# A change to a kernel

A Trainium2 kernel in Tile. Each change is traced through the code before it is run; then its result is given, and at the end why.

## The inputs

The reference program's inputs, by name, type and shape:

~~~text
x: float32 [64, 32, 256]
ctx_512: float32 [64, 257, 128]
L0_xattn_Wq: float32 [256, 1024]
L0_xattn_Wk: float32 [128, 1024]
L0_xattn_Wv: float32 [128, 1024]
L0_xattn_Wo: float32 [1024, 256]
L0_xattn_bo: float32 [256]
L0_attn_Wq: float32 [256, 256]
L0_attn_bq: float32 [256]
L0_attn_Wk: float32 [256, 256]
L0_attn_bk: float32 [256]
L0_attn_Wv: float32 [256, 256]
L0_attn_bv: float32 [256]
L0_attn_Wo: float32 [256, 256]
L0_attn_bo: float32 [256]
L0_attn_nrope_freq: float32 [1]
L0_ffn_Wr: float32 [8, 256]
L0_ffn_br: float32 [8]
L0_ffn_Wl1: float32 [8, 256, 1024]
L0_ffn_bl1: float32 [8, 1024]
L0_ffn_Wl2: float32 [8, 512, 256]
L0_ffn_bl2: float32 [8, 256]
L0_ffn_biases_N: float32 [8]
~~~

## The kernel

This version passes the check below.

~~~python
import math
from contextlib import ExitStack
import concourse.bass as bass
import concourse.tile as tile
from concourse import mybir
from concourse.masks import make_identity
from concourse._compat import with_exitstack
FP = mybir.dt.float32
U32 = mybir.dt.uint32
AF = mybir.ActivationFunctionType
ALU = mybir.AluOpType
AX = mybir.AxisListType
PSUM = bass.MemoryType.PSUM
P = 128
D = 256
TOK = 2048
NT = TOK // P
SEQ = 32
NB = 64
KVD = 128
M = 257
MC = 2
ML = MC * P
XH = 16
HD = 64
AH = 4
NE = 8
HID = 512
CAP = TOK
RW = D + NE + 1
NBK = (2 * TOK) // P + NE - 1
W1LEN = 2 * 2 * HID + 8
W2LEN = 5 * D
EARLY = 6
LATE = NBK - EARLY
LANES = 3
LIKELY = (34 - EARLY, 36 - EARLY)
EPS = 1e-5
BASE = 10000.0
MIN_L = 1.0 - 17 / 100.0
SDT_L = (BASE - MIN_L * BASE) * 2.0
FAR = 64
ANGLE = 2.0 * math.pi / (SEQ - 1)
QK_SCALE = HD**-0.5
@with_exitstack
def block_kernel(
    ctx: ExitStack,
    tc: tile.TileContext,
    x: bass.AP,
    ctx_t: bass.AP,
    ctx_a: bass.AP,
    ctx_last: bass.AP,
    xwq: bass.AP,
    xwk_t: bass.AP,
    xwv: bass.AP,
    xwo: bass.AP,
    xbo: bass.AP,
    awqkv: bass.AP,
    abqkv: bass.AP,
    awo: bass.AP,
    abo: bass.AP,
    freq: bass.AP,
    wr_t: bass.AP,
    br: bass.AP,
    bias_n: bass.AP,
    wall1: bass.AP,
    wall2: bass.AP,
    out: bass.AP,
):
    nc = tc.nc
    SP = mybir.EngineType.SP
    ctx.enter_context(tc.manual_schedule(engines={SP, mybir.EngineType.PE}))
    const = ctx.enter_context(tc.tile_pool(name="const", bufs=1))
    ps = ctx.enter_context(tc.tile_pool(name="ps", bufs=3, space=PSUM))
    ident = const.tile([P, P], FP, name="ident")
    make_identity(nc, ident)
    minus_half = const.tile([P, 1], FP, name="minus_half")
    nc.gpsimd.memset(minus_half, -0.5)
    zero = const.tile([P, 1], FP, name="zero")
    nc.gpsimd.memset(zero, 0.0)
    expert_id = const.tile([P, NE], FP, name="expert_id")
    nc.gpsimd.iota(
        expert_id, [[1, NE]], base=0, channel_multiplier=0, allow_small_or_imprecise_dtypes=True
    )
    def load(dst, src):
        nc.sync.dma_start(out=dst, in_=src)
    xs = {}
    xbo_bc = const.tile([P, D], FP, name="xbo_bc")
    xwq_sb = const.tile([P, 2, XH * HD], FP, name="xwq_sb")
    xwk_sb = const.tile([P, XH // 2, KVD], FP, name="xwk_sb")
    xwv_sb = const.tile([P, XH * HD], FP, name="xwv_sb")
    xwo_sb = const.tile([P, XH // 2, D], FP, name="xwo_sb")
    last_sb = const.tile([P, NB], FP, name="last_sb")
    def pool(name, bufs):
        return ctx.enter_context(tc.tile_pool(name=name, bufs=bufs))
    kvp = pool("kv", 2)
    xrp = pool("xr", 8)
    def load_tokens(t):
        xs[t] = xrp.tile([P, D], FP, tag="x", name=f"x{t}")
        load(xs[t], x[t * P : (t + 1) * P, :])
    def load_context(t):
        kv = kvp.tile([P, W1LEN], FP, tag="kv", name=f"kv{t}")
        kvT = kv[:, : 4 * M].rearrange("p (b m) -> p b m", b=4)
        kvA = kv[:, 4 * M : 4 * M + 4 * ML].rearrange("p (b c d) -> p b c d", b=4, c=MC)
        load(kvT, ctx_t[:, 4 * t : 4 * t + 4, :])
        load(kvA, ctx_a[:, 4 * t : 4 * t + 4, :, :])
        return kvT, kvA
    base = const.tile([P, 1], FP, name="base")
    for t in range(2):
        load_tokens(t)
    for i in range(4):
        w = slice(4 * HD * i, 4 * HD * (i + 1))
        load(xwq_sb[:, :, w], xwq[:, w].rearrange("(c p) k -> p c k", p=P))
        load(xwk_sb[:, 2 * i : 2 * i + 2, :], xwk_t[w, :].rearrange("(c p) k -> p c k", p=P))
    context0 = load_context(0)
    load(xwv_sb, xwv)
    load(last_sb, ctx_last)
    load(xwo_sb, xwo.rearrange("(c p) k -> p c k", p=P))
    for t in range(2, 4):
        load_tokens(t)
    load(xbo_bc, xbo.partition_broadcast(P))
    awqkv_sb = const.tile([P, 2, 3 * D], FP, name="awqkv_sb")
    awo_sb = const.tile([P, 2, D], FP, name="awo_sb")
    abqkv_bc = const.tile([P, 3 * D], FP, name="abqkv_bc")
    abo_bc = const.tile([P, D], FP, name="abo_bc")
    wr_sb = const.tile([P, 2, NE], FP, name="wr_sb")
    br_bc = const.tile([P, NE], FP, name="br_bc")
    bn_bc = const.tile([P, NE], FP, name="bn_bc")
    load(awqkv_sb, awqkv.rearrange("(c p) k -> p c k", p=P))
    load(abqkv_bc, abqkv.partition_broadcast(P))
    load(awo_sb, awo.rearrange("(c p) k -> p c k", p=P))
    load(abo_bc, abo.partition_broadcast(P))
    load(wr_sb, wr_t.rearrange("(c p) k -> p c k", p=P))
    load(br_bc, br.partition_broadcast(P))
    load(bn_bc, bias_n.partition_broadcast(P))
    cos = const.tile([P, 1, 16], FP, name="cos")
    sin = const.tile([P, 1, 16], FP, name="sin")
    routed = tc.dram_tile([NE * CAP, RW], FP, name="routed")
    qp = pool("q", 2)
    pp = pool("p", 2)
    ptp = pool("pt", 2)
    wk = pool("wk", 2)
    sm = pool("sm", 4)
    xp = pool("xp", 3)
    tb = pool("tb", 1)
    def bank(shape, name):
        return ps.tile([P] + shape, FP, tag="a", name=name)
    def normed(t, name, xn=None, pinned=False):
        st = sm.tile([P, 6], FP, tag="st", name=f"st{name}{t}")
        mv = sm.tile([P, 2], FP, tag="mv", name=f"mv{name}{t}")
        first = nc.vector.bn_stats(st, xs[t])
        if pinned:
            tc.keep_in_program_order(first)
        nc.vector.bn_aggr(mv, st)
        ve = sm.tile([P, 1], FP, tag="ve", name=f"ve{name}{t}")
        nc.vector.tensor_scalar(ve, mv[:, 1:2], EPS, None, ALU.add)
        rstd = sm.tile([P, 1], FP, tag="rstd", name=f"rstd{name}{t}")
        nc.gpsimd.tensor_tensor(rstd, ve, minus_half, ALU.pow)
        if xn is None:
            xn = wk.tile([P, D], FP, tag="xn", name=f"xn{name}{t}")
        nc.vector.tensor_scalar(xn, xs[t], mv[:, 0:1], rstd, ALU.subtract, ALU.mult)
        return xn
    def transposed(dst, src, n, name):
        pt = bank([n, P], f"tr{name}")
        for k in range(n):
            nc.tensor.transpose(pt[:, k, :], src[:, k * P : (k + 1) * P], ident)
        nc.scalar.copy(dst, pt)
    u_last = tc.dram_tile([4, NB * 4, D], FP, name="u_last")
    def last_rows():
        v_last = wk.tile([P, XH // 2, NB], FP, tag="v_last", bufs=1, name="v_last")
        pv = bank([XH // 2, NB], "pv")
        for m in range(XH // 2):
            nc.tensor.matmul(
                pv[:, m, :], xwv_sb[:, m * P : (m + 1) * P], last_sb, start=True, stop=True
            )
        nc.scalar.copy(v_last, pv)
        yield
        u_all = wk.tile([P, XH, 4, SEQ], FP, tag="cT", name="u_all")
        u_all = u_all.rearrange("p (a h) b n -> p a (h b n)", a=2)
        u_sb = [u_all[:, par, :].rearrange("p (m d) -> p m d", d=D) for par in range(2)]
        for half in range(2):
            pu = [bank([2, D], f"pu{half}_{par}") for par in range(2)]
            for i in range(2):
                for mm in range(2):
                    m = 4 * half + 2 * i + mm
                    for par in range(2):
                        r = par * HD
                        nc.tensor.matmul(
                            pu[par][mm * NB : (mm + 1) * NB, i, :],
                            v_last[r : r + HD, m, :],
                            xwo_sb[r : r + HD, m, :],
                            start=True,
                            stop=True,
                        )
            nc.vector.tensor_copy(u_sb[0][:, 2 * half : 2 * half + 2, :], pu[0])
            nc.scalar.copy(u_sb[1][:, 2 * half : 2 * half + 2, :], pu[1])
            yield
        for h4 in range(4):
            r = h4 // 2 * NB
            load(
                u_last[h4].rearrange("(s g) d -> s g d", g=4),
                u_sb[h4 % 2][r : r + NB, :, :],
            )
    def load_last(t):
        for h4 in range(4):
            load(
                u_ring[t % 3][h4 * 32 : h4 * 32 + 16, :],
                u_last[h4, 16 * t : 16 * t + 16, :],
            )
    queries = {}
    def cross_queries(c):
        xqT = wk.tile([P, 2, 2 * P], FP, tag="xqT", name=f"xqT{c}")
        xns = [normed(2 * c + j, "q", pinned=(c == 1)) for j in range(2)]
        yield
        for j in range(2):
            transposed(xqT[:, :, j * P : (j + 1) * P], xns[j], 2, f"q{2 * c + j}")
        qh = wk.tile([P, XH // 2, 2 * P], FP, tag="qh", bufs=1, name=f"qh{c}")
        q = qp.tile([P, 8, XH, SEQ], FP, tag="q", name=f"q{c}")
        queries[c] = q
        def of_heads(i):
            pq = [bank([2, 8, SEQ], f"pq{c}_{i}_{par}") for par in range(2)]
            for mm in range(2):
                m = 2 * i + mm
                for par in range(2):
                    r = par * HD
                    nc.tensor.matmul(
                        pq[par][:, mm, :, :].rearrange("p b n -> p (b n)"),
                        xwk_sb[r : r + HD, m, :],
                        qh[r : r + HD, m, :],
                        start=True,
                        stop=True,
                    )
            for par in range(2):
                dst = q[:, :, 4 * i + par : 4 * i + par + 3 : 2, :]
                dst = dst.rearrange("p b h n -> p h b n")
                if par:
                    nc.scalar.copy(dst, pq[par])
                else:
                    nc.vector.tensor_copy(dst, pq[par])
        for i in range(4):
            yield
            pq = bank([2, 2 * P], f"pqh{c}_{i}")
            for mm in range(2):
                m = 2 * i + mm
                for k in range(2):
                    nc.tensor.matmul(
                        pq[:, mm, :],
                        xwq_sb[:, k, m * P : (m + 1) * P],
                        xqT[:, k, :],
                        start=(k == 0),
                        stop=(k == 1),
                    )
            nc.scalar.mul(qh[:, 2 * i : 2 * i + 2, :], pq, QK_SCALE)
            if i:
                yield
                of_heads(i - 1)
        yield
        of_heads(3)
    def cross_probs(t, b, kvT):
        qb = queries[t // 2][:, 4 * (t % 2) + b, :, :].rearrange("p h n -> p (h n)")
        sums = sm.tile([P, 4], FP, tag="sums", name=f"sums{t}_{b}")
        inv = sm.tile([P, 4], FP, tag="inv", name=f"inv{t}_{b}")
        pr = pp.tile([P, 4, M], FP, tag="pr", name=f"pr{t}_{b}")
        probs[t, b] = pr
        for g in range(4):
            s = ps.tile([P, M], FP, tag="s", name=f"s{t}_{b}_{g}")
            nc.tensor.matmul(
                s, qb[:, g * P : (g + 1) * P], kvT[:, b, :], start=True, stop=True
            )
            nmx = sm.tile([P, 1], FP, tag="nmx", name=f"nmx{t}_{b}_{g}")
            nc.vector.tensor_reduce(nmx, s, AX.X, ALU.max, negate=True)
            nc.scalar.activation(
                pr[:, g, :], s, AF.Exp, bias=nmx, accum_out=sums[:, g : g + 1]
            )
            if g % 2:
                two = slice(g - 1, g + 1)
                nc.vector.reciprocal(inv[:, two], sums[:, two])
                for i in (g - 1, g):
                    nc.vector.tensor_scalar(
                        pr[:, i, :ML], pr[:, i, :ML], inv[:, i : i + 1], None, ALU.mult
                    )
            if g < 3:
                yield
        last = p_last[t % 2][b]
        nc.vector.tensor_tensor(last[:, 4 * b : 4 * b + 4], pr[:, :, ML], inv, ALU.mult)
    def probs_transposed(t, b, j, pr, pts):
        tp = ps.tile([P, 4 * P], FP, tag="t", bufs=2, name=f"tp{t}_{b}_{j}")
        for g in range(4):
            nc.tensor.transpose(
                tp[:, g * P : (g + 1) * P], pr[:, g, j * P : (j + 1) * P], ident
            )
        pt = ptp.tile([P, 4 * P], FP, tag=f"pt{j}", name=f"pt{t}_{b}_{j}")
        nc.scalar.copy(pt, tp)
        pts.append(pt)
    def cross_mix(t, b, pts, kvA, cT):
        pa = bank([4 * P], f"pa{t}_{b}")
        for j in range(MC):
            nc.tensor.matmul(
                pa, kvA[:, b, j, :], pts[j], start=(j == 0), stop=(j == MC - 1)
            )
        nc.scalar.copy(cT[:, :, b, :], pa.rearrange("p (h n) -> p h n", n=SEQ))
    def cross_output(t, cT, lastT, ut):
        xb = wk.tile([P, D], FP, tag="xb", name=f"xb{t}")
        nc.gpsimd.tensor_tensor(xb, xs[t], xbo_bc, ALU.add)
        ov = wk.tile([P, XH // 2, P], FP, tag="ov", bufs=1, name=f"ov{t}")
        for half in range(2):
            pv = bank([4, P], f"pov{t}_{half}")
            for i in range(4):
                m = 4 * half + i
                for par in range(2):
                    h = 2 * m + par
                    nc.tensor.matmul(
                        pv[par * HD : (par + 1) * HD, i, :],
                        xwv_sb[:, h * HD : (h + 1) * HD],
                        cT[:, h, :, :].rearrange("p b n -> p (b n)"),
                        start=True,
                        stop=True,
                    )
            if half:
                nc.scalar.copy(ov[:, 4:, :], pv)
            else:
                nc.vector.tensor_copy(ov[:, :4, :], pv)
        yield
        po = bank([D], f"po{t}")
        nc.tensor.matmul(
            po, lastT.rearrange("p b n -> p (b n)"), ut, start=True, stop=False
        )
        for m in range(XH // 2):
            nc.tensor.matmul(
                po, ov[:, m, :], xwo_sb[:, m, :], start=False, stop=(m == XH // 2 - 1)
            )
            if m == 3:
                yield
        nc.vector.tensor_tensor(xs[t], po, xb, ALU.add)
    def self_attention(t, xn):
        xaT = wk.tile([P, 2, P], FP, tag="xaT", name=f"xaT{t}")
        transposed(xaT, xn, 2, f"s{t}")
        yield
        qkv = wk.tile([P, 3 * D], FP, tag="qkv", name=f"qkv{t}")
        for lo, hi in ((0, 512), (512, 768)):
            pq = bank([hi - lo], f"pqkv{t}_{lo}")
            for k in range(2):
                nc.tensor.matmul(
                    pq, xaT[:, k, :], awqkv_sb[:, k, lo:hi], start=(k == 0), stop=(k == 1)
                )
            nc.vector.tensor_tensor(qkv[:, lo:hi], pq, abqkv_bc[:, lo:hi], ALU.add)
        yield
        heads = qkv[:, : 2 * D].rearrange("p (h d) -> p h d", d=HD)
        x1, x2 = heads[:, :, 32:48], heads[:, :, 48:64]
        cb, sb = cos.to_broadcast([P, 2 * AH, 16]), sin.to_broadcast([P, 2 * AH, 16])
        x1s = wk.tile([P, 2 * AH, 16], FP, tag="x1s", name=f"x1s{t}")
        x2s = wk.tile([P, 2 * AH, 16], FP, tag="x2s", name=f"x2s{t}")
        tc.keep_in_program_order(nc.vector.tensor_tensor(x1s, x1, sb, ALU.mult))
        nc.vector.tensor_tensor(x2s, x2, sb, ALU.mult)
        nc.vector.tensor_tensor(x1, x1, cb, ALU.mult)
        nc.vector.tensor_tensor(x2, x2, cb, ALU.mult)
        nc.vector.tensor_tensor(x1, x1, x2s, ALU.subtract)
        nc.vector.tensor_tensor(x2, x2, x1s, ALU.add)
        yield
        qkT = wk.tile([P, 4, P], FP, tag="qkT", name=f"qkT{t}")
        transposed(qkT, qkv, 4, f"qk{t}")
        yield
        sc = wk.tile([P, 2, 2, SEQ], FP, tag="sc", name=f"sc{t}")
        mx = sm.tile([P, 2, 2, 1], FP, tag="amx", name=f"amx{t}")
        for par in range(2):
            pss = bank([2, SEQ], f"pss{t}_{par}")
            r = par * HD
            for hh in range(2):
                for b in range(4):
                    nc.tensor.matmul(
                        pss[b * SEQ : (b + 1) * SEQ, hh, :],
                        qkT[r : r + HD, hh, b * SEQ : (b + 1) * SEQ],
                        qkT[r : r + HD, 2 + hh, b * SEQ : (b + 1) * SEQ],
                        start=True,
                        stop=True,
                    )
            nc.vector.tensor_reduce(mx[:, par, :, :], pss, AX.X, ALU.max)
            nc.vector.tensor_tensor(
                sc[:, par, :, :],
                pss,
                mx[:, par, :, :].to_broadcast([P, 2, SEQ]),
                ALU.subtract,
            )
        scf = sc.rearrange("p a h s -> p (a h) s")
        pr = wk.tile([P, AH, SEQ], FP, tag="apr", name=f"apr{t}")
        nc.scalar.activation(pr, scf, AF.Exp, bias=zero, scale=QK_SCALE)
        sums = sm.tile([P, AH, 1], FP, tag="asums", name=f"asums{t}")
        nc.vector.tensor_reduce(sums, pr, AX.X, ALU.add)
        inv = sm.tile([P, AH, 1], FP, tag="ainv", name=f"ainv{t}")
        nc.vector.reciprocal(inv, sums)
        nc.vector.tensor_tensor(pr, pr, inv.to_broadcast([P, AH, SEQ]), ALU.mult)
        dg = diag[t % 2]
        for b in range(4):
            r = slice(b * SEQ, (b + 1) * SEQ)
            nc.vector.transpose(dg[r, :, r], pr[r, :, :])
        yield
        pot = bank([2, P], f"pot{t}")
        for h in range(AH):
            par, hh = h % 2, h // 2
            nc.tensor.matmul(
                pot[par * HD : (par + 1) * HD, hh, :],
                qkv[:, 2 * D + h * HD : 2 * D + (h + 1) * HD],
                dg[:, par * 2 + hh, :],
                start=True,
                stop=True,
            )
        oT = wk.tile([P, 2, P], FP, tag="oT", name=f"oT{t}")
        nc.scalar.copy(oT, pot)
        yield
        xb = wk.tile([P, D], FP, tag="xb", name=f"axb{t}")
        nc.gpsimd.tensor_tensor(xb, xs[t], abo_bc, ALU.add)
        po = bank([D], f"apo{t}")
        for k in range(2):
            nc.tensor.matmul(po, oT[:, k, :], awo_sb[:, k, :], start=(k == 0), stop=(k == 1))
        nc.vector.tensor_tensor(xs[t], po, xb, ALU.add)
        queue = nc.sync if t < NT - 2 else nc.gpsimd
        queue.dma_start(out=out[t * P : (t + 1) * P, :], in_=xs[t])
    def route(t, xr):
        nc.gpsimd.tensor_copy(xr[:, RW - 1 : RW], token[:, t : t + 1])
        xT = wk.tile([P, 2, P], FP, tag="xrT", name=f"xrT{t}")
        transposed(xT, xr, 2, f"r{t}")
        yield
        pr = bank([NE], f"pr{t}")
        for k in range(2):
            nc.tensor.matmul(pr, xT[:, k, :], wr_sb[:, k, :], start=(k == 0), stop=(k == 1))
        sc = sm.tile([P, NE], FP, tag="rsc", name=f"rsc{t}")
        nc.vector.tensor_tensor(sc, pr, br_bc, ALU.add)
        sel = sm.tile([P, NE], FP, tag="rsel", name=f"rsel{t}")
        nc.vector.tensor_tensor(sel, sc, bn_bc, ALU.add)
        top = sm.tile([P, 8], FP, tag="rtop", name=f"rtop{t}")
        nc.vector.max(top, sel)
        idx = sm.tile([P, 8], U32, tag="ridx", name=f"ridx{t}")
        nc.vector.max_index(idx, top, sel)
        idf = sm.tile([P, 2, 1], FP, tag="ridf", name=f"ridf{t}")
        nc.vector.tensor_copy(idf[:, :, 0], idx[:, 0:2])
        two = sm.tile([P, 2, NE], FP, tag="rtwo", name=f"rtwo{t}")
        nc.vector.tensor_tensor(
            two, expert_id2, idf.to_broadcast([P, 2, NE]), ALU.is_equal
        )
        both = sm.tile([P, NE], FP, tag="rboth", name=f"rboth{t}")
        nc.vector.tensor_tensor(both, two[:, 0, :], two[:, 1, :], ALU.add)
        nmx = sm.tile([P, 1], FP, tag="rnmx", name=f"rnmx{t}")
        nc.vector.tensor_reduce(nmx, sc, AX.X, ALU.max, negate=True)
        ex = sm.tile([P, NE], FP, tag="rex", name=f"rex{t}")
        nc.scalar.activation(ex, sc, AF.Exp, bias=nmx)
        nc.vector.tensor_tensor(ex, ex, both, ALU.mult)
        tot = sm.tile([P, 1], FP, tag="rtot", name=f"rtot{t}")
        nc.vector.tensor_reduce(tot, ex, AX.X, ALU.add)
        inv = sm.tile([P, 1], FP, tag="rinv", name=f"rinv{t}")
        nc.vector.reciprocal(inv, tot)
        ew = xr[:, D : D + NE]
        nc.vector.tensor_scalar(ew, ex, inv, None, ALU.mult)
        yield
        pk = bank([NE], f"pk{t}")
        nc.tensor.matmul(pk, before, both, start=True, stop=False)
        nc.tensor.matmul(pk, ones, seen, start=False, stop=True)
        at = sm.tile([P, 1, NE], FP, tag="rat", name=f"rat{t}")
        nc.vector.tensor_tensor(at[:, 0, :], pk, region[:, 0, :], ALU.add)
        nc.vector.tensor_tensor(seen, seen, both, ALU.add)
        nc.vector.tensor_tensor(two, two, at.to_broadcast([P, 2, NE]), ALU.mult)
        slot = sm.tile([P, 2], FP, tag="rslot", name=f"rslot{t}")
        nc.vector.tensor_reduce(slot, two, AX.X, ALU.add)
        slots = sm.tile([P, 2], U32, tag="rslots", name=f"rslots{t}")
        nc.vector.tensor_copy(slots, slot)
        for k in range(2):
            nc.gpsimd.indirect_dma_start(
                out=routed[:, :],
                out_offset=bass.IndirectOffsetOnAxis(ap=slots[:, k : k + 1], axis=0),
                in_=xr,
                in_offset=None,
            )
    def rest(t, cT, lastT, ut):
        yield from cross_output(t, cT, lastT, ut)
        xn = normed(t, "s")
        yield
        yield from self_attention(t, xn)
        xr = wk.tile([P, RW], FP, tag="xr", name=f"xr{t}")
        normed(t, "r", xr[:, 0:D])
        yield
        yield from route(t, xr)
    def small(shape, name, dt=FP):
        return tb.tile([P] + shape, dt, name=name)
    def counted(name):
        pc = bank([NE], f"pc_{name}")
        nc.tensor.matmul(pc, ones, seen, start=True, stop=True)
        count = small([1, NE], f"count_{name}")
        nc.vector.tensor_copy(count[:, 0, :], pc)
        return count
    def in_blocks(count, more, name):
        rounded = small([NE], f"rounded_{name}", U32)
        nc.vector.tensor_scalar(rounded, count[:, 0, :], float(more), None, ALU.add)
        whole = small([NE], f"whole_{name}", U32)
        nc.vector.tensor_scalar(whole, rounded, 7, None, ALU.logical_shift_right)
        blocks = small([1, NE], f"blocks_{name}")
        nc.vector.tensor_copy(blocks[:, 0, :], whole)
        return blocks
    def up_to(blocks, name):
        by = tb.tile([P, NE, NE], FP, tag="up_to", name=f"up_to_by_{name}")
        nc.vector.tensor_tensor(by, upto, blocks.to_broadcast([P, NE, NE]), ALU.mult)
        last = small([1, NE], f"up_to_{name}")
        nc.vector.tensor_reduce(last[:, 0, :], by, AX.X, ALU.add)
        return last
    def over_blocks(op, a, b, name):
        n = max(a.shape[1], b.shape[1])
        by = tb.tile([P, n, NE], FP, tag="by", bufs=2, name=f"{name}_by")
        nc.vector.tensor_tensor(by, a, b, op)
        total = small([n, 1], name)
        nc.vector.tensor_reduce(total, by, AX.X, ALU.add)
        return by, total
    lanes = []
    def lane_of_queries(i):
        flat = qp.tile([P, 8, XH, SEQ], FP, tag="q", name=f"lane{i}")
        flat = flat.rearrange("p a h n -> p (a h n)")
        lanes.append((flat[:, :W1LEN], flat[:, W1LEN : W1LEN + W2LEN]))
    def number(meta, k, b, most):
        return nc.values_load(
            meta[0:1, k, b : b + 1],
            engines=[SP],
            min_val=0,
            max_val=most,
            skip_runtime_bounds_check_because="formed from counts that bound it",
        )
    class Blocks:
        def __init__(self, name, n, lane):
            self.name, self.n, self.lane = name, n, lane
            self.meta = small([3, n], f"meta_{name}", U32)
            self.mine = small([n, NE], f"mine_{name}")
            self.gate = small([n], f"gate_{name}")
            self.to = small([n], f"to_{name}", U32)
            self.valid = self.spare = None
            self.xgs, self.xTs, self.ps, self.gs, self.experts = {}, {}, {}, {}, {}
        def gathered(self, b):
            xg = xp.tile([P, RW], FP, tag="xg", bufs=5, name=f"xg_{self.name}{b}")
            at = number(self.meta, 0, b, NE * CAP - P)
            nc.sync.dma_start(out=xg, in_=routed[bass.ds(at, P), :])
            self.xgs[b] = xg
        def weights(self, b, layers, sure=False):
            if b not in self.experts:
                e = number(self.meta, 1, b, NE - 1)
                self.experts[b] = e, {} if sure else {"cond": number(self.meta, 2, b, 1) > 0}
            e, cond = self.experts[b]
            for i in layers:
                nc.sync.dma_start(
                    out=lanes[self.lane(b)][i], in_=(wall1, wall2)[i][bass.ds(e * P, P), :], **cond
                )
        def prepared(self, b):
            xg = self.xgs.pop(b)
            pt = bank([2, P], f"pxT_{self.name}{b}")
            for k in range(2):
                nc.tensor.transpose(pt[:, k, :], xg[:, k * P : (k + 1) * P], ident)
            xT = xp.tile([P, 2, P], FP, tag="bxT", bufs=2, name=f"bxT_{self.name}{b}")
            nc.scalar.copy(xT, pt)
            self.xTs[b] = xT
            gates = xp.tile([P, NE], FP, tag="gates", name=f"gates_{self.name}{b}")
            nc.vector.tensor_tensor(gates, xg[:, D : D + NE], self.mine[:, b, :], ALU.mult)
            one = slice(b, b + 1)
            nc.vector.tensor_reduce(self.gate[:, one], gates, AX.X, ALU.add)
            if self.valid is None:
                nc.vector.tensor_copy(self.to[:, one], xg[:, RW - 1 : RW])
            else:
                nc.vector.scalar_tensor_tensor(
                    self.to[:, one], xg[:, RW - 1 : RW], self.valid[:, one],
                    self.spare[:, one], ALU.mult, ALU.add,
                )
        def first_half(self, b):
            self.ps[b] = [
                ps.tile([P, 4, P], FP, tag="s", name=f"pa_{self.name}{b}"),
                ps.tile([P, 4, P], FP, tag="t", bufs=2, name=f"pb_{self.name}{b}"),
            ]
            self.of_half(b, 0)
        def of_half(self, b, half):
            w, _ = lanes[self.lane(b)]
            for j in range(4):
                for k in range(2):
                    lo = k * 2 * HID + (half * 4 + j) * P
                    nc.tensor.matmul(
                        self.ps[b][half][:, j, :], w[:, lo : lo + P], self.xTs[b][:, k, :],
                        start=(k == 0), stop=(k == 1),
                    )
        def second_half(self, b):
            self.of_half(b, 1)
            w, _ = lanes[self.lane(b)]
            pa, pb = self.ps.pop(b)
            del self.xTs[b]
            bias = 4 * HID
            sa = ptp.tile([P, 4 * P], FP, tag="pt0", name=f"sa_{self.name}{b}")
            g = ptp.tile([P, 4 * P], FP, tag="pt1", name=f"g_{self.name}{b}")
            for j in range(4):
                nc.scalar.activation(
                    sa[:, j * P : (j + 1) * P], pa[:, j, :], AF.Silu,
                    bias=w[:, bias + j : bias + j + 1],
                )
            for j in range(4):
                nc.vector.scalar_tensor_tensor(
                    g[:, j * P : (j + 1) * P], pb[:, j, :],
                    w[:, bias + 4 + j : bias + 5 + j], sa[:, j * P : (j + 1) * P],
                    ALU.add, ALU.mult,
                )
            self.gs[b] = g
        def combined(self, b):
            _, w = lanes[self.lane(b)]
            g = self.gs.pop(b)
            py = bank([D], f"py_{self.name}{b}")
            for j in range(4):
                nc.tensor.matmul(
                    py, g[:, j * P : (j + 1) * P], w[:, j * D : (j + 1) * D],
                    start=(j == 0), stop=(j == 3),
                )
            y = xp.tile([P, D], FP, tag="y", bufs=4, name=f"y_{self.name}{b}")
            nc.vector.tensor_tensor(y, py, w[:, 4 * D :], ALU.add)
            nc.vector.tensor_scalar(y, y, self.gate[:, b : b + 1], None, ALU.mult)
            nc.gpsimd.indirect_dma_start(
                out=out[:, :],
                out_offset=bass.IndirectOffsetOnAxis(ap=self.to[:, b : b + 1], axis=0),
                in_=y,
                in_offset=None,
                compute_op=ALU.add,
            )
    def early_blocks():
        bl = Blocks("early", EARLY, lambda b: b % 2)
        count = counted("early")
        full = in_blocks(count, 0, "early")
        last = up_to(full, "early")
        wide = [P, EARLY, NE]
        blk = early.rearrange("p a (l o) -> p (a l) o", o=1)
        past, eb = over_blocks(
            ALU.is_ge, blk.to_broadcast(wide), last.to_broadcast(wide), "eb_early"
        )
        _, begin = over_blocks(ALU.mult, past, full.to_broadcast(wide), "begin_early")
        nc.vector.tensor_tensor(bl.mine, early_expert, eb.to_broadcast(wide), ALU.is_equal)
        first = small([EARLY], "first_early")
        nc.vector.tensor_tensor(first, blk[:, :, 0], begin[:, :, 0], ALU.subtract)
        nc.vector.tensor_scalar(first, first, float(P), None, ALU.mult)
        ebf = eb[:, :, 0]
        nc.vector.scalar_tensor_tensor(
            bl.meta[:, 0, :], ebf, float(CAP), first, ALU.mult, ALU.add
        )
        nc.vector.tensor_copy(bl.meta[:, 1, :], ebf)
        nc.vector.tensor_tensor(bl.meta[:, 2, 2:], ebf[:, 2:], ebf[:, :-2], ALU.not_equal)
        done = small([1, NE], "done")
        nc.vector.tensor_tensor(done, full, last, ALU.subtract)
        nc.vector.tensor_scalar(done, done, float(EARLY), 0.0, ALU.add, ALU.max)
        nc.vector.tensor_tensor(done, done, full, ALU.min)
        return bl, done
    def late_blocks(done):
        bl = Blocks("late", LATE, lambda b: (b + 2) % LANES)
        count = counted("late")
        nb = in_blocks(count, P - 1, "late")
        nc.vector.tensor_tensor(nb, nb, done, ALU.subtract)
        nc.vector.tensor_scalar(nb[:, 0, 0:1], nb[:, 0, 0:1], 1.0, None, ALU.max)
        last = up_to(nb, "late")
        total = small([1], "total", U32)
        nc.vector.tensor_copy(total, last[:, 0, NE - 1 : NE])
        used = small([LATE // LANES, LANES], "used")
        nc.vector.tensor_scalar(
            used.rearrange("p i l -> p (i l)"), late, last[:, 0, NE - 1 : NE], None, ALU.is_lt
        )
        length = small([LANES], "length")
        nc.vector.tensor_reduce(length, used.rearrange("p i l -> p l i"), AX.X, ALU.add)
        blk = small([LATE // LANES, LANES], "blk")
        nc.vector.scalar_tensor_tensor(blk, used, -float(FAR), in_lane, ALU.mult, ALU.add)
        nc.vector.tensor_scalar(blk[:, :, 1], blk[:, :, 1], length[:, 0:1], None, ALU.add)
        nc.vector.tensor_scalar(
            blk[:, :, 2], blk[:, :, 2], length[:, 0:1], length[:, 1:2], ALU.add, ALU.add
        )
        blk = blk.rearrange("p i (l o) -> p (i l) o", o=1)
        wide = [P, LATE, NE]
        _, eb = over_blocks(
            ALU.is_ge, blk.to_broadcast(wide), last.to_broadcast(wide), "eb_late"
        )
        skew = small([1, NE], "skew")
        nc.vector.tensor_tensor(skew, nb, done, ALU.add)
        nc.vector.tensor_tensor(skew, skew, last, ALU.subtract)
        nc.vector.tensor_tensor(bl.mine, late_expert, eb.to_broadcast(wide), ALU.is_equal)
        _, skews = over_blocks(ALU.mult, bl.mine, skew.to_broadcast(wide), "skews")
        _, many = over_blocks(ALU.mult, bl.mine, count.to_broadcast(wide), "many")
        ebf, manyf = eb[:, :, 0], many[:, :, 0]
        first = small([LATE], "first")
        nc.vector.tensor_tensor(first, blk[:, :, 0], skews[:, :, 0], ALU.add)
        nc.vector.tensor_scalar(first, first, float(P), None, ALU.mult)
        start = small([LATE], "start")
        nc.vector.tensor_scalar(start, manyf, float(P), 0.0, ALU.subtract, ALU.max)
        nc.vector.tensor_tensor(start, start, first, ALU.min)
        expert = small([LATE], "expert")
        nc.vector.tensor_scalar(expert, ebf, float(NE - 1), None, ALU.min)
        nc.vector.scalar_tensor_tensor(
            bl.meta[:, 0, :], expert, float(CAP), start, ALU.mult, ALU.add
        )
        nc.vector.tensor_copy(bl.meta[:, 1, :], expert)
        other = small([LATE], "other")
        nc.vector.tensor_tensor(
            other[:, LANES:], ebf[:, LANES:], ebf[:, :-LANES], ALU.not_equal
        )
        nc.gpsimd.memset(other[:, :LANES], 1.0)
        nc.vector.scalar_tensor_tensor(
            bl.meta[:, 2, :], ebf, float(NE), other, ALU.is_lt, ALU.mult
        )
        place = small([LATE], "place")
        nc.vector.tensor_scalar(place, start, row, None, ALU.add)
        bl.valid = small([LATE], "valid")
        nc.vector.tensor_tensor(bl.valid, place, manyf, ALU.is_lt)
        nc.vector.tensor_tensor(first, place, first, ALU.is_ge)
        nc.vector.tensor_tensor(bl.valid, bl.valid, first, ALU.mult)
        bl.spare = small([LATE], "spare")
        nc.vector.tensor_scalar(
            bl.spare, bl.valid, 1.0, minus_spare, ALU.subtract, ALU.mult
        )
        return bl, total
    def rotary_tables():
        with tc.tile_pool(name="rope", bufs=1) as rp:
            pos = rp.tile([P, 1], FP, name="pos")
            for s in range(P // SEQ):
                nc.gpsimd.iota(
                    pos[s * SEQ : (s + 1) * SEQ, :],
                    [[0, 1]],
                    base=0,
                    channel_multiplier=1,
                    allow_small_or_imprecise_dtypes=True,
                )
            sig = rp.tile([P, 1], FP, name="sig")
            tc.keep_in_program_order(
                nc.scalar.activation(sig, base, AF.Exp, bias=zero, scale=-1.0)
            )
            tc.keep_in_program_order(nc.vector.tensor_scalar(sig, sig, 1.0, None, ALU.add))
            nc.vector.reciprocal(sig, sig)
            base2 = rp.tile([P, 1], FP, name="base2")
            nc.vector.tensor_scalar(base2, sig, SDT_L, MIN_L * BASE, ALU.mult, ALU.add)
            part = rp.tile([P, 1], FP, name="part")
            nc.gpsimd.memset(part, -1.0 / 16.0)
            root = [rp.tile([P, 1], FP, name=f"root{i}") for i in range(4)]
            nc.gpsimd.tensor_tensor(root[0], base2, part, ALU.pow)
            inv_freq = rp.tile([P, 16], FP, name="inv_freq")
            nc.vector.memset(inv_freq[:, 0:1], 1.0)
            for i in range(4):
                n = 1 << i
                nc.vector.tensor_scalar(
                    inv_freq[:, n : 2 * n], inv_freq[:, 0:n], root[i], None, ALU.mult
                )
                if i < 3:
                    nc.vector.tensor_tensor(root[i + 1], root[i], root[i], ALU.mult)
            def of_16(name):
                return rp.tile([P, 16], FP, name=name)
            t8, sq, s8, c8 = of_16("t8"), of_16("sq"), of_16("s8"), of_16("c8")
            nc.vector.tensor_scalar(t8, inv_freq, pos, ANGLE / 8, ALU.mult, ALU.mult)
            nc.vector.tensor_tensor(sq, t8, t8, ALU.mult)
            def series(acc, highest):
                nc.vector.tensor_scalar(acc, sq, term(highest), None, ALU.mult)
                for n in range(highest - 2, 1, -2):
                    nc.vector.scalar_tensor_tensor(acc, acc, term(n), sq, ALU.add, ALU.mult)
            def term(n):
                return (-1.0) ** (n // 2) / math.factorial(n)
            series(s8, 11)
            nc.vector.scalar_tensor_tensor(s8, s8, 1.0, t8, ALU.add, ALU.mult)
            series(c8, 10)
            nc.vector.tensor_scalar(c8, c8, 1.0, None, ALU.add)
            def doubled(s1, c1, s2, c2, name):
                nc.vector.scalar_tensor_tensor(s2, s1, 2.0, c1, ALU.mult, ALU.mult)
                square = of_16(name)
                nc.vector.tensor_tensor(square, s1, s1, ALU.mult)
                nc.vector.tensor_scalar(c2, square, -2.0, 1.0, ALU.mult, ALU.add)
            s4, c4, s2, c2 = of_16("s4"), of_16("c4"), of_16("s2"), of_16("c2")
            doubled(s8, c8, s4, c4, "square8")
            doubled(s4, c4, s2, c2, "square4")
            doubled(s2, c2, sin[:, 0, :], cos[:, 0, :], "square2")
    steps = (
        ("", "far", "ahead", "near", "far", ""),
        ("near", "far", "", "near", "far", ""),
        ("ahead", "far", "ahead", "near", "far", "ahead"),
        ("near", "", "ahead", "near", "", "far"),
        ("", "far", "ahead", "near", "far", ""),
        ("near", "far", "", "near", "far", ""),
        ("ahead", "far", "ahead", "near", "far", "ahead"),
        ("", "", "near", "near", "", "far"),
    )
    kvs, probs = {0: context0}, {}
    seqs = [(t, b) for t in range(NT) for b in range(4)]
    work = {"near": last_rows(), "far": iter(()), "ahead": cross_queries(0)}
    next(work["ahead"])
    diag = [const.tile([P, AH, P], FP, name=f"diag{i}") for i in range(2)]
    for d in diag:
        nc.vector.memset(d, 0.0)
    u_ring = [const.tile([P, D], FP, name=f"u{i}") for i in range(3)]
    p_last = [
        [const.tile([P, 32], FP, name=f"p_last{i}_{b}") for b in range(4)] for i in range(2)
    ]
    for u in u_ring:
        nc.vector.memset(u, 0.0)
    for ring in p_last:
        for p in ring:
            nc.vector.memset(p, 0.0)
    def iota(shape, pattern, base, by_partition, name):
        it = const.tile([P] + shape, FP, name=name)
        nc.gpsimd.iota(
            it,
            pattern,
            base=base,
            channel_multiplier=by_partition,
            allow_small_or_imprecise_dtypes=True,
        )
        return it
    ones = const.tile([P, P], FP, name="ones")
    nc.gpsimd.memset(ones, 1.0)
    before = iota([P], [[1, P]], 0, -1, "before")
    nc.vector.tensor_scalar(before, before, 0.0, None, ALU.is_gt)
    region = iota([1, NE], [[0, 1], [CAP, NE]], 0, 0, "region")
    expert_id2 = iota([2, NE], [[0, 2], [1, NE]], 0, 0, "expert_id2")
    upto = iota([NE, NE], [[1, NE], [-1, NE]], 0, 0, "upto")
    nc.vector.tensor_scalar(upto, upto, 0.0, None, ALU.is_ge)
    late = iota([LATE], [[1, LATE]], 0, 0, "late")
    in_lane = iota([LATE // LANES, LANES], [[1, LATE // LANES], [0, LANES]], FAR, 0, "in_lane")
    late_expert = iota([LATE, NE], [[0, LATE], [1, NE]], 0, 0, "late_expert")
    early = iota([EARLY // 2, 2], [[1, EARLY // 2], [EARLY // 2, 2]], 0, 0, "early")
    early_expert = iota([EARLY, NE], [[0, EARLY], [1, NE]], 0, 0, "early_expert")
    row = iota([1], [[0, 1]], 0, 1, "row")
    minus_spare = iota([1], [[0, 1]], -TOK, -1, "minus_spare")
    token = iota([NT], [[P, NT]], 0, 1, "token")
    seen = const.tile([P, NE], FP, name="seen")
    nc.gpsimd.memset(seen, 0.0)
    none = xp.tile([P, RW], FP, tag="xg", bufs=5, name="none")
    nc.gpsimd.memset(none, 0.0)
    for e in range(NE):
        load(routed[e * CAP : e * CAP + P, :], none)
    load(out[TOK : TOK + P, :], none[:, :D])
    warm = bank([P], "warm")
    for _ in range(10):
        nc.tensor.matmul(warm, ident, ident, start=True, stop=True)
    scores = cross_probs(0, 0, kvs[0][0])
    for i in range(5):
        next(work["ahead"])
    next(scores)
    for i in range(2):
        next(work["ahead"])
    next(scores)
    for _ in work["ahead"]:
        pass
    for _ in scores:
        pass
    for n, (t, b) in enumerate(seqs):
        if n == 1:
            work["ahead"] = cross_queries(1)
            next(work["ahead"])
        if n == 2:
            next(work["ahead"])
        if n == 3:
            load(base, freq.partition_broadcast(P))
        if n == 5:
            rotary_tables()
        if t == NT - 1 and b == 0:
            blocks, done = early_blocks()
            lane_of_queries(0)
        if b == 0:
            cT = wk.tile([P, XH, 4, SEQ], FP, tag="cT", name=f"cT{t}")
            lastT = wk.tile([P, 4, SEQ], FP, tag="lastT", name=f"lastT{t}")
            if t + 1 < NT:
                kvs[t + 1] = load_context(t + 1)
            if t % 2 == 0 and t + 4 < NT:
                for j in (t + 4, t + 5):
                    load_tokens(j)
        place = iter(steps[4 * (t % 2) + b])
        def step():
            name = next(place)
            if name:
                next(work[name], None)
        scores = iter(())
        if n + 1 < len(seqs):
            t1, b1 = seqs[n + 1]
            scores = cross_probs(t1, b1, kvs[t1][0])
        pr, pts = probs.pop((t, b)), []
        probs_transposed(t, b, 0, pr, pts)
        step()
        next(scores, None)
        next(scores, None)
        step()
        probs_transposed(t, b, 1, pr, pts)
        nc.vector.transpose(lastT[:, b, :], p_last[t % 2][b])
        next(scores, None)
        step()
        next(scores, None)
        step()
        step()
        cross_mix(t, b, pts, kvs[t][1], cT)
        step()
        if t == NT - 1 and b == 1:
            load_last(t)
            blocks.weights(0, (0, 1), sure=True)
            for i in range(EARLY - 1):
                blocks.gathered(i)
        if b == 3:
            if t < NT - 1:
                load_last(t)
            if t % 2:
                for _ in work["ahead"]:
                    pass
                if t + 3 < NT:
                    work["ahead"] = cross_queries((t + 3) // 2)
                    next(work["ahead"])
            for _ in work["far"]:
                pass
            work["far"] = work["near"]
            work["near"] = rest(t, cT, lastT, u_ring[t % 3])
    lane_of_queries(1)
    lane2 = wk.tile([P, XH, 4, SEQ], FP, tag="cT", name="lane2b")
    lane2 = lane2.rearrange("p h b n -> p (h b n)")
    lanes.append((kvp.tile([P, W1LEN], FP, tag="kv", name="lane2a"), lane2[:, :W2LEN]))
    load(lanes[2][0], wall1[:P, :])
    load(lanes[2][1], wall2[:P, :])
    blocks.weights(1, (0, 1), sure=True)
    def do(units):
        for unit in units.split():
            if unit in work:
                next(work[unit], None)
            else:
                b = int(unit[1:])
                {
                    "x": blocks.prepared,
                    "a": blocks.first_half,
                    "b": blocks.second_half,
                    "c": blocks.combined,
                }[unit[0]](b)
                if unit[0] == "c" and b + 2 < EARLY:
                    blocks.weights(b + 2, (0, 1))
    do("near far x0")
    blocks.gathered(EARLY - 1)
    do("far near near a0 far x1 b0 near far near near c0 near a1 near far b1 x2 far a2 near c1")
    do("far near x3 b2 a3 near c2 near x4 b3 near a4")
    late, total = late_blocks(done)
    do("c3")
    for b in range(3):
        late.gathered(b)
    do("b4 x5 a5 c4")
    late.weights(1, (0, 1))
    do("b5")
    late.prepared(0)
    early_ones, blocks = blocks, late
    def run(lo, hi, before=None):
        for b in range(lo, hi):
            if b + 3 < hi:
                blocks.gathered(b + 3)
            if b + 1 < hi:
                blocks.prepared(b + 1)
            blocks.first_half(b)
            if b > lo:
                blocks.combined(b - 1)
                if b - 1 + LANES < hi:
                    blocks.weights(b - 1 + LANES, (1,))
            elif before:
                before()
            blocks.second_half(b)
            if b + LANES < hi:
                blocks.weights(b + LANES, (0,))
            if b == 4:
                yield
        blocks.combined(hi - 1)
    def and_run(lo, hi):
        for b in range(lo, min(lo + 3, hi)):
            blocks.gathered(b)
            blocks.weights(b, (0, 1))
        blocks.prepared(lo)
        for _ in run(lo, hi):
            pass
    def last_early():
        early_ones.combined(EARLY - 1)
        late.weights(2, (0, 1))
    main = run(0, LIKELY[0], last_early)
    next(main)
    used = nc.values_load(
        total[0:1, :],
        min_val=0,
        max_val=LATE,
        skip_runtime_bounds_check_because="formed from counts that bound it",
    )
    for _ in main:
        pass
    with tc.If(used > LIKELY[0]):
        and_run(LIKELY[0], LIKELY[1])
        with tc.If(used > LIKELY[1]):
            and_run(LIKELY[1], LATE)
def kernel(**inputs):
    import numpy as np
    import concourse.bacc as bacc
    from concourse.bass_utils import run_bass_kernel_spmd
    a = {k: np.asarray(v) for k, v in inputs.items()}
    ctx512 = a["ctx_512"]
    def by_row(name, n):
        w = a[f"L0_ffn_{name}"].reshape(NE, n, P, -1)
        return w.transpose(0, 2, 1, 3).reshape(NE * P, -1)
    laid = {
        "x": a["x"].reshape(TOK, D),
        "ctx_t": ctx512.transpose(2, 0, 1),
        "ctx_a": ctx512[:, :ML].reshape(NB, MC, P, KVD).transpose(2, 0, 1, 3),
        "ctx_last": ctx512[:, ML].T,
        "xwq": a["L0_xattn_Wq"],
        "xwk_t": a["L0_xattn_Wk"].T,
        "xwv": a["L0_xattn_Wv"],
        "xwo": a["L0_xattn_Wo"],
        "xbo": a["L0_xattn_bo"],
        "awqkv": np.concatenate([a[f"L0_attn_W{n}"] for n in "qkv"], axis=1),
        "abqkv": np.concatenate([a[f"L0_attn_b{n}"] for n in "qkv"]),
        "awo": a["L0_attn_Wo"],
        "abo": a["L0_attn_bo"],
        "freq": a["L0_attn_nrope_freq"],
        "wr_t": a["L0_ffn_Wr"].T,
        "br": a["L0_ffn_br"],
        "bias_n": a["L0_ffn_biases_N"],
        "wall1": np.concatenate([by_row("Wl1", 2), by_row("bl1", 8)], axis=1),
        "wall2": np.concatenate(
            [by_row("Wl2", 4), np.repeat(a["L0_ffn_bl2"], P, axis=0)], axis=1
        ),
    }
    nc = bacc.Bacc("TRN2", target_bir_lowering=False, num_devices=1)
    arrays, args = {}, []
    for name, v in laid.items():
        v = np.ascontiguousarray(v)
        arrays[f"in_{name}"] = v
        args.append(
            nc.dram_tensor(
                f"in_{name}", v.shape, mybir.dt.from_np(v.dtype), kind="ExternalInput"
            ).ap()
        )
    args.append(nc.dram_tensor("out_x", (TOK + P, D), FP, kind="ExternalOutput").ap())
    with tile.TileContext(nc) as tc:
        block_kernel(tc, *args)
    r = run_bass_kernel_spmd(nc, [arrays], core_ids=[0])
    return r.results[0]["out_x"][:TOK].reshape(NB, SEQ, D)
~~~

## The check

Each version is built for the chip and then run in the instruction-level simulator with its race detector on. The run must end, and the outputs must be finite and agree with the reference within bounds. A version can fail by a data race, a semaphore race, a deadlock, NaN or inf, wrong values, a read of memory that it has not written, or a refusal by the build. The simulator fills memory that was never written with NaN and refuses most reads of bytes that still belong to an earlier tile. Tile gives a tile its slot at its first write; tiles of one tag take their slots in the order in which the code first writes them, while other ready work may be reordered; a deadlock over slots is found when the kernel is built.

## Change 1, to the kernel above

~~~diff
--- before.py
+++ after.py
@@ -60,6 +60,7 @@
     awo: bass.AP,
     abo: bass.AP,
     freq: bass.AP,
+    wr: bass.AP,
     wr_t: bass.AP,
     br: bass.AP,
     bias_n: bass.AP,
@@ -143,6 +144,11 @@
     sm = pool("sm", 4)
     xp = pool("xp", 3)
     tb = pool("tb", 1)
+    wr_rows = []
+    for e in range(NE):
+        tag, bufs = (("y", 4), ("bxT", 2), ("gates_wr", 2))[(e > 3) + (e > 5)]
+        wr_rows.append(xp.tile([P, D], FP, tag=tag, bufs=bufs, name=f"wr_row{e}"))
+        load(wr_rows[e], wr[e, :].partition_broadcast(P))
     def bank(shape, name):
         return ps.tile([P] + shape, FP, tag="a", name=name)
     def normed(t, name, xn=None, pinned=False):
@@ -417,14 +423,27 @@
         queue.dma_start(out=out[t * P : (t + 1) * P, :], in_=xs[t])
     def route(t, xr):
         nc.gpsimd.tensor_copy(xr[:, RW - 1 : RW], token[:, t : t + 1])
-        xT = wk.tile([P, 2, P], FP, tag="xrT", name=f"xrT{t}")
-        transposed(xT, xr, 2, f"r{t}")
-        yield
-        pr = bank([NE], f"pr{t}")
-        for k in range(2):
-            nc.tensor.matmul(pr, xT[:, k, :], wr_sb[:, k, :], start=(k == 0), stop=(k == 1))
         sc = sm.tile([P, NE], FP, tag="rsc", name=f"rsc{t}")
-        nc.vector.tensor_tensor(sc, pr, br_bc, ALU.add)
+        if t < NT - 2:
+            sums = sm.tile([P, NE], FP, tag="rsums", name=f"rsums{t}")
+            for half in range(2):
+                for e in range(NE // 2 * half, NE // 2 * (half + 1)):
+                    prod = xp.tile([P, D], FP, tag="xg", bufs=5, name=f"rprod{t}_{e}")
+                    nc.gpsimd.tensor_tensor(prod, xr[:, 0:D], wr_rows[e], ALU.mult)
+                    nc.vector.tensor_reduce(sums[:, e : e + 1], prod, AX.X, ALU.add)
+                if half == 0:
+                    yield
+            nc.vector.tensor_tensor(sc, sums, br_bc, ALU.add)
+        else:
+            xT = wk.tile([P, 2, P], FP, tag="xaT", name=f"xrT{t}")
+            transposed(xT, xr, 2, f"r{t}")
+            yield
+            pr = bank([NE], f"pr{t}")
+            for k in range(2):
+                nc.tensor.matmul(
+                    pr, xT[:, k, :], wr_sb[:, k, :], start=(k == 0), stop=(k == 1)
+                )
+            nc.vector.tensor_tensor(sc, pr, br_bc, ALU.add)
         sel = sm.tile([P, NE], FP, tag="rsel", name=f"rsel{t}")
         nc.vector.tensor_tensor(sel, sc, bn_bc, ALU.add)
         top = sm.tile([P, 8], FP, tag="rtop", name=f"rtop{t}")
@@ -999,6 +1018,7 @@
         "awo": a["L0_attn_Wo"],
         "abo": a["L0_attn_bo"],
         "freq": a["L0_attn_nrope_freq"],
+        "wr": a["L0_ffn_Wr"],
         "wr_t": a["L0_ffn_Wr"].T,
         "br": a["L0_ffn_br"],
         "bias_n": a["L0_ffn_biases_N"],
~~~

### Trace

1. Hunks in order.
 - Signature: `wr` is added before `wr_t`.
 - After the pools: eight `wr_rows` tiles, [128, 256] FP, in `xp`. Tags are "y" (4 slots), "bxT" (2) and the new "gates_wr" (2). Each is loaded on SP by a broadcast DMA.
 - `route`: the transpose, tag "xrT" and the two `wr_sb` matmuls are dropped for t < 14. In their place come `prod` tiles in `xp` tag "xg" (5 slots), a gpsimd multiply, a vector reduce into `sums` (tag "rsums"), and a yield after four experts. For t = 14 and 15 the old path stays, with `xT` in tag "xaT".
 - Host: `"wr"` is added to `laid`.

2. Arguments and shapes. `laid` is passed in insertion order, and "wr" stands between "freq" and "wr_t" in both places. `wr_t` is `L0_ffn_Wr.T` and is loaded into [P, 2, NE], so it is 256 x 8 and `wr` is 8 x 256. `wr[e, :]` has 256 elements and matches `[P, D]`. This closes.

3. Tags of the rows. The index `(e > 3) + (e > 5)` gives 0 for e = 0..3, 1 for e = 4, 5 and 2 for e = 6, 7. That is four in "y", two in "bxT" and two in "gates_wr", so every row has its own slot with none shared. Each row is written by its DMA before the first `route`.

4. Space. Tag "xrT" goes: [P, 2, P] FP is 1024 bytes, times 2 slots in `wk`, so minus 2048. "gates_wr" adds 2 x 1024 = 2048. "rsums" adds four small slots of 32 bytes of data each. A `prod` of 1024 bytes fits an "xg" slot of 265 x 4 = 1060 bytes. "y" and "bxT" already held 1024-byte tiles. Growth is a few hundred bytes at most.

5. Operands. `nc.gpsimd.tensor_tensor(prod, xr[:, 0:D], wr_rows[e], ALU.mult)` has all operands in SBUF, and `prod` is written whole before the reduce. The Trainium skill's PSUM page bars GpSimd from PSUM, and no PSUM operand is here. `sums[:, e : e + 1]` is written for e = 0..7 before `sc` reads it: segment one writes 0..3, segment two writes 4..7. `xr[:, 0:D]` comes from `normed(t, "r", ...)` one segment earlier.

6. Do the rows in "y" and "bxT" outlive their slots? Their last reader is `route(13)`. The first later tile in "bxT" is `bxT_early0` in `prepared(0)`, reached by `do("near far x0")` after the main loop. At t = 15, b = 3, `for _ in work["far"]` drains the generator of t = 13. So every row read precedes `x0` in program order, and "y" is next written later still, in `c0`. This closes.

7. Tag "xaT" with two slots for t = 14, 15. `xrT14` is written after `xaT14` has been read by the qkv matmuls. Each tile is read in the segment after its write, and the two generators hold at most one such tile each, so two slots suffice for the interleaving.

8. Tag "xg", five slots. Its users are now `none`, the `rprod` tiles, and the gathers `xg_early*` and `xg_late*`. Does any gather hold a slot while a `route` still needs one? The segments of `rest(t)` must be counted:
 - `cross_output` yields twice.
 - `rest` yields after `normed(t, "s")`: 3.
 - `self_attention` yields after the transpose (4), qkv (5), rotary (6), qkT (7), scores (8) and oT (9).
 - `normed(t, "r")` is followed by yield 10.
 - Segment 11 opens `route` with prods 0..3; segment 12 has prods 4..7 through `ew`; segment 13 has pk and the scatters.

9. Early trips. For a middle t, four prods fall in each of segments 11 and 12, each read by one reduce soon after. Five slots rotate freely, and `none` is released once the initial loads have read it.

10. The last trips, for rest(13). It is set as "near" at the end of t = 13. During t = 14, `steps[0..3]` contain near 1, 2, 1 and 2 times: six calls, segments 1 to 6. At the end of t = 14 it becomes "far". During t = 15:
 - `steps[4]` has far twice: segments 7 and 8 (b = 0).
 - `steps[5]` has far twice: 9 and 10 (b = 1).
 - `steps[6]` has far twice: 11 and 12 (b = 2).
 - `steps[7]` has far once: 13 (b = 3).

11. At t = 15, b = 1, after all six `step()` calls, the code runs `for i in range(EARLY - 1): blocks.gathered(i)`. EARLY is 6, so `xg_early0` to `xg_early4` are written: five tiles, all five "xg" slots. Their readers are in `prepared(0..4)`, called from `do`, all after the main loop. Then b = 2 runs segment 11 of rest(13), whose `t < NT - 2` test is 13 < 14, true. `rprod13_0` is therefore the sixth tile and needs the slot of `xg_early0`.

12. Could the scheduler move `prepared(0)` ahead and free the slot? It reads the tile with `nc.tensor.transpose(pt[:, k, :], xg[...], ident)`. PE is under `manual_schedule`, so it keeps code order. Ahead of that transpose on PE stands `nc.tensor.matmul(pk, before, both, ...)` of `route(13)`, segment 13. `both` needs `two`, `idf`, `idx`, `sel`, `sc` and `sums`, and the reduces need `rprod13_0`. The ring is: rprod13_0 waits for the release of xg_early0, the release waits for the PE transpose, the transpose stands behind pk of t = 13, and pk waits for rprod13_0.

13. Could `rprod13_0` take its slot before the gathers? Tiles of one tag are first written in code order, and the gathers come first. Their DMAs depend on nothing of `route(13)`: `counted("early")` was traced at b = 0, and the route 13 scatters come later in code. So the five slots fill and the sixth request never gets one. In the old code, `route(13)` used "xrT" and PSUM instead, outside "xg".

14. Weighing. Shapes, space, row lifetimes and operands hold. The slot ring of steps 11 to 13 does not depend on timing, since both the tag order and the PE order are fixed. It would be met when the kernel is built, before any value is computed. The forecast is a deadlock over the "xg" slots at t = 15, b = 2.

Verdict before the run: it deadlocks (chance of passing: 3 in 100).

### Result

The version deadlocked.

~~~text
DeadlockException: Deadlock detected!
Tile rprod13_0_7137 (needed by I-7138, InstTensorTensor from kernel.py::432) is waiting for a slot of tag 'xg' of pool 'xp' (bufs=5); all of that tag's slots are held by xg_early0_7086, xg_early1_7091, xg_early2_7096, xg_early3_7101, xg_early4_7106.
If the tiles on a line above must be live at the same time, raise bufs= for their tag or give some of them another tag.
  line 1041, in kernel: with tile.TileContext(nc) as tc:
~~~

## Trying a fix

Steps 11 to 13 found it: rprod13_0, wanted by I-7138, is the sixth "xg" tile behind xg_early0 to xg_early4, with bufs=5. The guard `t < NT - 2` admits t = 13; only its products follow the gathers, so t = 13 must take the matmul branch.

~~~diff
--- before.py
+++ after.py
@@ -425,5 +425,5 @@
         nc.gpsimd.tensor_copy(xr[:, RW - 1 : RW], token[:, t : t + 1])
         sc = sm.tile([P, NE], FP, tag="rsc", name=f"rsc{t}")
-        if t < NT - 2:
+        if t < NT - 3:
             sums = sm.tile([P, NE], FP, tag="rsums", name=f"rsums{t}")
             for half in range(2):
~~~

`rest(12)` runs its segments 11 to 13 during t = 14, so every product precedes the gathers at t = 15, b = 1. The new risk is "xaT": at t = 15, b = 2, xrT13 and xaT14 are live together, but they fill exactly its two slots, and xaT13 was read long before. No tag grows. A second fault hidden in the rows or the reduces remains possible, but the operands and lifetimes look sound. Chance of passing: 88 in 100.

The patched version passed the check.

The run confirms that the build no longer stops and that the outputs pass; it does not prove the added hunks one by one, and the patched version was not run on a chip. The patch cures the fault for the check: route 13 asks nothing of "xg". It gives up part of the change, since thirteen of the sixteen token tiles, not fourteen, route by products. The matmul branch for t = 13 is one cure, not the only one: the message itself names more `bufs=` or another tag, and neither was tried.

## Why change 1 failed

The rule that decides the case is the check's: tiles of one tag are first written in the order in which the code writes them, so a later request cannot overtake earlier tiles that hold every slot. Before the change no route used "xg"; `route` kept its transpose in "xrT" and PSUM. With `NT - 3`, the last products are route 12's, at t = 14, b = 2, before any early gather.

On a chip. The build stops while the instructions are being ordered, so no program exists and nothing reaches a chip.

The trace in hindsight. Steps 8, 10 and 11 decided it by placing the first product of route 13 one iteration after the gathers had taken all the slots; step 12 closed the ring through PE order, and the message bears out step 13. In the patched version the rows' last reader is route 12, earlier than step 6 has it, so that closing still holds. The patch also puts `xrT13` into "xaT"; the pass agrees with the forecast that two slots are enough.

To carry over. When new tiles borrow an existing tag, find where in code order each is first written, counting the segments where a generator is stepped across iterations. Then check whether earlier tiles already hold all of the tag's slots while a reader of theirs stands, by a fixed engine order or by data, behind work that needs the new tiles.
